# The output stage: transpose back, residual add, final layer norm and store, redistributed over the engines by quarter

A Trainium2 kernel in raw Bass, reviewed for correctness before it was run.

## The reference

~~~python
import numpy as np
import jax
import jax.numpy as jnp
def _softmax(x, axis=-1):
    return jax.nn.softmax(x, axis=axis)
def _gelu(x):
    return jax.nn.gelu(x, approximate=True)
def _silu(x):
    return jax.nn.silu(x)
def _sigmoid(x):
    return jax.nn.sigmoid(x)
def _layernorm(x, axis=-1, eps=1e-05):
    m = jnp.mean(x, axis=axis, keepdims=True)
    v = jnp.var(x, axis=axis, keepdims=True)
    return (x - m) / jnp.sqrt(v + eps)
def _scatter_add(tgt, idx, src, axis=0):
    return tgt.at[idx].add(src)
def _segment_sum(src, seg, n):
    return jax.ops.segment_sum(src, seg, n)
kernel_name = 'mk_adj_resnorm_d4_adj_r2_a3e782'
def setup_inputs(seed: int=0):
    np.random.seed(seed)
    _w = jnp.asarray
    def _rec_inputs():
        import jax
        import jax.numpy as jnp
        _gk = jax.random.key(seed)
        x = -0.0003929 + 0.9999 * jax.random.normal(jax.random.fold_in(_gk, 1), (64, 128, 128), jnp.float32)
        _a = jax.random.bernoulli(jax.random.fold_in(_gk, 2), 0.03125, (128, 128))
        _a = jnp.logical_or(_a, jnp.swapaxes(_a, -1, -2))
        _a = jnp.logical_or(_a, jnp.eye(128, dtype=bool))
        _af = _a.astype(jnp.float32)
        _af = _af * jax.random.uniform(jax.random.fold_in(_gk, 3), (128, 128), jnp.float32, 0.05, 1)
        adj = _af
        return (x, adj)
    x, adj = _rec_inputs()
    def _L0_gnn_setup():
        import jax, jax.numpy as jnp
        import numpy as np
        EPS = 1e-05
        def _batchnorm(x, gamma, beta):
            mu = jnp.mean(x, axis=0)
            var = jnp.var(x, axis=0)
            return (x - mu) * jax.lax.rsqrt(var + EPS) * gamma + beta
        key = jax.random.key(seed)
        ks = jax.random.split(key, 4)
        b, n, d, h, o = (32, 1024, 128, 256, 128)
        features = jax.random.normal(ks[0], (b, n, d), dtype=jnp.float32)
        A = jax.random.uniform(ks[1], (n, n), dtype=jnp.float32)
        lim1 = float(np.sqrt(6.0 / (d + h)))
        W1 = jax.random.uniform(ks[2], (h, d), minval=-lim1, maxval=lim1, dtype=jnp.float32)
        b1 = jnp.zeros((h,), jnp.float32)
        lim2 = float(np.sqrt(6.0 / (h + o)))
        W2 = jax.random.uniform(ks[3], (o, h), minval=-lim2, maxval=lim2, dtype=jnp.float32)
        b2 = jnp.zeros((o,), jnp.float32)
        g1 = jnp.ones((h,), jnp.float32)
        be1 = jnp.zeros((h,), jnp.float32)
        g2 = jnp.ones((o,), jnp.float32)
        be2 = jnp.zeros((o,), jnp.float32)
        return {'features': features, 'A': A, 'W1': W1, 'b1': b1, 'g1': g1, 'be1': be1, 'W2': W2, 'b2': b2, 'g2': g2, 'be2': be2}
    _L0_gnn_all = _L0_gnn_setup()
    _L0_gnn_in = {k: v for k, v in _L0_gnn_all.items() if k in ('W1', 'b1', 'g1', 'be1', 'W2', 'b2', 'g2', 'be2')}
    del _L0_gnn_all
    def _L1_gnn_setup():
        import jax, jax.numpy as jnp
        import numpy as np
        B, N, D_IN, HID, D_OUT = (64, 512, 128, 128, 128)
        key = jax.random.key(seed)
        kf, ka, kw1, kw2 = jax.random.split(key, 4)
        features = jax.random.normal(kf, (B, N, D_IN), dtype=jnp.float32)
        A = jax.random.uniform(ka, (N, N), dtype=jnp.float32)
        A = 0.5 * (A + A.T)
        lim1 = float(np.sqrt(6.0 / (D_IN + HID)))
        lim2 = float(np.sqrt(6.0 / (HID + D_OUT)))
        W1 = jax.random.uniform(kw1, (D_IN, HID), minval=-lim1, maxval=lim1, dtype=jnp.float32)
        b1 = jnp.zeros((HID,), jnp.float32)
        W2 = jax.random.uniform(kw2, (HID, D_OUT), minval=-lim2, maxval=lim2, dtype=jnp.float32)
        b2 = jnp.zeros((D_OUT,), jnp.float32)
        return {'features': features, 'A': A, 'W1': W1, 'b1': b1, 'W2': W2, 'b2': b2}
    _L1_gnn_all = _L1_gnn_setup()
    _L1_gnn_in = {k: v for k, v in _L1_gnn_all.items() if k in ('W1', 'b1', 'W2', 'b2')}
    del _L1_gnn_all
    def _L2_gnn_setup():
        import jax, jax.numpy as jnp
        import numpy as np
        BT, N, D, HEADS, E = (512, 64, 128, 4, 256)
        LRELU_SLOPE = 0.2
        EPS = 1e-08
        key = jax.random.key(seed)
        ks = jax.random.split(key, 8)
        d = D
        return {'H': jax.random.normal(ks[0], (BT, N, d), jnp.float32), 'W_lin': jax.random.normal(ks[1], (d, d), jnp.float32) / np.sqrt(d).astype(np.float32), 'W_val': jax.random.normal(ks[2], (d, d), jnp.float32) / np.sqrt(d).astype(np.float32), 'a': jax.random.normal(ks[3], (HEADS, d // HEADS), jnp.float32), 'W_out': jax.random.normal(ks[4], (d, d), jnp.float32) / np.sqrt(d).astype(np.float32), 'A0': jax.random.uniform(ks[5], (N, N), jnp.float32), 'src': jax.random.randint(ks[6], (E,), 0, N, jnp.int32), 'dst': jax.random.randint(ks[7], (E,), 0, N, jnp.int32)}
    _L2_gnn_all = _L2_gnn_setup()
    _L2_gnn_in = {k: v for k, v in _L2_gnn_all.items() if k in ('W_lin', 'W_val', 'a', 'W_out', 'src', 'dst')}
    del _L2_gnn_all
    def _L3_gnn_setup():
        import jax, jax.numpy as jnp
        import numpy as np
        B, T, D, H = (64, 1024, 128, 128)
        MAX_SKIP = 4
        def _lstm_last(Wih, Whh, bih, bhh, xs):
            N, _, Hd = xs.shape
            bias = bih + bhh
            def step(carry, x_t):
                h, c = carry
                g = x_t @ Wih.T + h @ Whh.T + bias
                i, f, gg, o = jnp.split(g, 4, axis=-1)
                c = jax.nn.sigmoid(f) * c + jax.nn.sigmoid(i) * jnp.tanh(gg)
                h = jax.nn.sigmoid(o) * jnp.tanh(c)
                return ((h, c), None)
            init = (jnp.zeros((N, Hd), xs.dtype), jnp.zeros((N, Hd), xs.dtype))
            (h_last, _), _ = jax.lax.scan(step, init, jnp.swapaxes(xs, 0, 1))
            return h_last
        key = jax.random.key(seed)
        ks = jax.random.split(key, 8)
        s = 0.05
        x = jax.random.normal(ks[0], (B, T, D), jnp.float32)
        adj = jax.random.uniform(ks[1], (T, T), jnp.float32) / T
        Wg0 = jax.random.normal(ks[2], (D, H), jnp.float32) * s
        bg0 = jnp.zeros((H,), jnp.float32)
        Wg1 = jax.random.normal(ks[3], (H, H), jnp.float32) * s
        bg1 = jnp.zeros((H,), jnp.float32)
        Wih = jax.random.normal(ks[4], (MAX_SKIP, 4 * H, H), jnp.float32) * s
        Whh = jax.random.normal(ks[5], (MAX_SKIP, 4 * H, H), jnp.float32) * s
        bih = jax.random.normal(ks[6], (MAX_SKIP, 4 * H), jnp.float32) * s
        bhh = jax.random.normal(ks[7], (MAX_SKIP, 4 * H), jnp.float32) * s
        return dict(x=x, adj=adj, Wg0=Wg0, bg0=bg0, Wg1=Wg1, bg1=bg1, Wih=Wih, Whh=Whh, bih=bih, bhh=bhh)
    _L3_gnn_all = _L3_gnn_setup()
    _L3_gnn_in = {k: v for k, v in _L3_gnn_all.items() if k in ('Wg0', 'bg0', 'Wg1', 'bg1', 'Wih', 'Whh', 'bih', 'bhh')}
    del _L3_gnn_all
    return {'x': x, 'adj': adj, 'L0_gnn_W1': _L0_gnn_in['W1'], 'L0_gnn_b1': _L0_gnn_in['b1'], 'L0_gnn_g1': _L0_gnn_in['g1'], 'L0_gnn_be1': _L0_gnn_in['be1'], 'L0_gnn_W2': _L0_gnn_in['W2'], 'L0_gnn_b2': _L0_gnn_in['b2'], 'L0_gnn_g2': _L0_gnn_in['g2'], 'L0_gnn_be2': _L0_gnn_in['be2'], 'L1_gnn_W1': _L1_gnn_in['W1'], 'L1_gnn_b1': _L1_gnn_in['b1'], 'L1_gnn_W2': _L1_gnn_in['W2'], 'L1_gnn_b2': _L1_gnn_in['b2'], 'L2_gnn_W_lin': _L2_gnn_in['W_lin'], 'L2_gnn_W_val': _L2_gnn_in['W_val'], 'L2_gnn_a': _L2_gnn_in['a'], 'L2_gnn_W_out': _L2_gnn_in['W_out'], 'L2_gnn_src': _L2_gnn_in['src'], 'L2_gnn_dst': _L2_gnn_in['dst'], 'L3_gnn_Wg0': _L3_gnn_in['Wg0'], 'L3_gnn_bg0': _L3_gnn_in['bg0'], 'L3_gnn_Wg1': _L3_gnn_in['Wg1'], 'L3_gnn_bg1': _L3_gnn_in['bg1'], 'L3_gnn_Wih': _L3_gnn_in['Wih'], 'L3_gnn_Whh': _L3_gnn_in['Whh'], 'L3_gnn_bih': _L3_gnn_in['bih'], 'L3_gnn_bhh': _L3_gnn_in['bhh']}
def reference(x, adj, L0_gnn_W1, L0_gnn_b1, L0_gnn_g1, L0_gnn_be1, L0_gnn_W2, L0_gnn_b2, L0_gnn_g2, L0_gnn_be2, L1_gnn_W1, L1_gnn_b1, L1_gnn_W2, L1_gnn_b2, L2_gnn_W_lin, L2_gnn_W_val, L2_gnn_a, L2_gnn_W_out, L2_gnn_src, L2_gnn_dst, L3_gnn_Wg0, L3_gnn_bg0, L3_gnn_Wg1, L3_gnn_bg1, L3_gnn_Wih, L3_gnn_Whh, L3_gnn_bih, L3_gnn_bhh):
    import jax
    import jax.numpy as jnp
    def _L0_gnn_ref(features, A, W1, b1, g1, be1, W2, b2, g2, be2):
        import jax, jax.numpy as jnp
        import numpy as np
        EPS = 1e-05
        def _batchnorm(x, gamma, beta):
            mu = jnp.mean(x, axis=0)
            var = jnp.var(x, axis=0)
            return (x - mu) * jax.lax.rsqrt(var + EPS) * gamma + beta
        b, n, d = features.shape
        A_norm = A + jnp.eye(n, dtype=A.dtype)
        deg = jnp.sum(A_norm, axis=0) + jnp.sum(A_norm, axis=1) - jnp.diagonal(A_norm)
        dinv = jax.lax.rsqrt(deg)
        A_hat = A_norm * dinv[:, None] * dinv[None, :]
        agg = jnp.einsum('nm,bmd->bnd', A_hat, features)
        x = agg.reshape(-1, d)
        h = jax.nn.relu(_batchnorm(x @ W1.T + b1, g1, be1))
        out = h @ W2.T + b2
        out = _batchnorm(out, g2, be2)
        return out.reshape(b, n, -1)
    def _L1_gnn_ref(features, A, W1, b1, W2, b2):
        import jax, jax.numpy as jnp
        import numpy as np
        B, N, D_IN, HID, D_OUT = (64, 512, 128, 128, 128)
        deg = jnp.sum(A, axis=0) + jnp.sum(A, axis=1) - jnp.diagonal(A)
        d_inv_sqrt = jnp.where(deg > 0, jax.lax.rsqrt(deg), 0.0)
        L = jnp.diag(deg) - A
        L_norm = d_inv_sqrt[:, None] * L * d_inv_sqrt[None, :]
        _, U = jnp.linalg.eigh(L_norm)
        agg = jnp.einsum('mn,bnd->bmd', U.T, features)
        h = jax.nn.relu(agg @ W1 + b1)
        out = h @ W2 + b2
        return jnp.einsum('nm,bmd->bnd', U, out)
    def _L2_gnn_ref(H, W_lin, W_val, a, W_out, A0, src, dst):
        import jax, jax.numpy as jnp
        import numpy as np
        BT, N, D, HEADS, E = (512, 64, 128, 4, 256)
        LRELU_SLOPE = 0.2
        EPS = 1e-08
        bt, n, d = H.shape
        h, dh = a.shape
        Xq = (H @ W_lin.T).reshape(bt, n, h, dh)
        Xv = (H @ W_val.T).reshape(bt, n, h, dh)
        Qs = Xq[:, src]
        Kt = Xq[:, dst]
        e = jnp.einsum('behd,hd->beh', jax.nn.leaky_relu(Qs + Kt, LRELU_SLOPE), a)
        e = e + jnp.log(A0[src, dst] + EPS)[None, :, None]
        e_t = e.transpose(1, 0, 2)
        m = jax.ops.segment_max(e_t, src, num_segments=n)
        ex = jnp.exp(e_t - m[src])
        denom = jax.ops.segment_sum(ex, src, num_segments=n)
        attn = ex / denom[src]
        Vt = Xv[:, dst].transpose(1, 0, 2, 3)
        Y = jax.ops.segment_sum(attn[..., None] * Vt, src, num_segments=n)
        Y = Y.transpose(1, 0, 2, 3).reshape(bt, n, d)
        return Y @ W_out.T
    def _L3_gnn_ref(x, adj, Wg0, bg0, Wg1, bg1, Wih, Whh, bih, bhh):
        import jax, jax.numpy as jnp
        import numpy as np
        B, T, D, H = (64, 1024, 128, 128)
        MAX_SKIP = 4
        def _lstm_last(Wih, Whh, bih, bhh, xs):
            N, _, Hd = xs.shape
            bias = bih + bhh
            def step(carry, x_t):
                h, c = carry
                g = x_t @ Wih.T + h @ Whh.T + bias
                i, f, gg, o = jnp.split(g, 4, axis=-1)
                c = jax.nn.sigmoid(f) * c + jax.nn.sigmoid(i) * jnp.tanh(gg)
                h = jax.nn.sigmoid(o) * jnp.tanh(c)
                return ((h, c), None)
            init = (jnp.zeros((N, Hd), xs.dtype), jnp.zeros((N, Hd), xs.dtype))
            (h_last, _), _ = jax.lax.scan(step, init, jnp.swapaxes(xs, 0, 1))
            return h_last
        h = jax.nn.relu(jnp.einsum('ts,bsh->bth', adj, x @ Wg0 + bg0))
        h = jax.nn.relu(jnp.einsum('ts,bsh->bth', adj, h @ Wg1 + bg1))
        Bv, Tv, Hd = h.shape
        for p in range(1, MAX_SKIP + 1):
            nw = Tv // p
            wins = h[:, :nw * p, :].reshape(Bv * nw, p, Hd)
            last = _lstm_last(Wih[p - 1], Whh[p - 1], bih[p - 1], bhh[p - 1], wins)
            idx = jnp.arange(nw) * p + (p - 1)
            h = h.at[:, idx, :].set(last.reshape(Bv, nw, Hd))
        return h
    x = _layernorm(x + _L0_gnn_ref(x, adj, L0_gnn_W1, L0_gnn_b1, L0_gnn_g1, L0_gnn_be1, L0_gnn_W2, L0_gnn_b2, L0_gnn_g2, L0_gnn_be2), axis=-1)
    x = _layernorm(x + _L1_gnn_ref(x, adj, L1_gnn_W1, L1_gnn_b1, L1_gnn_W2, L1_gnn_b2), axis=-1)
    x = _layernorm(x + _L2_gnn_ref(x, L2_gnn_W_lin, L2_gnn_W_val, L2_gnn_a, L2_gnn_W_out, adj, L2_gnn_src, L2_gnn_dst), axis=-1)
    x = _layernorm(x + _L3_gnn_ref(x, adj, L3_gnn_Wg0, L3_gnn_bg0, L3_gnn_Wg1, L3_gnn_bg1, L3_gnn_Wih, L3_gnn_Whh, L3_gnn_bih, L3_gnn_bhh), axis=-1)
    return x
_drawn_inputs = setup_inputs
def setup_inputs(seed=0):
    import zlib
    import numpy as np
    out = dict(_drawn_inputs(seed))
    spreads = {'L0_gnn_b1': (0.0, 0.8),
     'L0_gnn_g1': (1.0, 0.2),
     'L0_gnn_be1': (0.0, 0.1),
     'L0_gnn_b2': (0.0, 0.8),
     'L0_gnn_g2': (1.0, 0.2),
     'L0_gnn_be2': (0.0, 0.1),
     'L1_gnn_b1': (0.0, 0.1),
     'L1_gnn_b2': (0.0, 0.1),
     'L3_gnn_bg0': (0.0, 0.1),
     'L3_gnn_bg1': (0.0, 0.347)}
    factors = {'L3_gnn_Whh': 8.0, 'L3_gnn_bih': 2.927, 'L3_gnn_bhh': 2.954}
    for name, (base, spread) in spreads.items():
        noise = np.random.default_rng([zlib.crc32(name.encode()), seed]).standard_normal(out[name].shape)
        drawn = base * np.exp(spread * noise) if base else spread * noise
        out[name] = jnp.asarray(drawn.astype(out[name].dtype))
    for name, factor in factors.items():
        out[name] = (out[name] * factor).astype(out[name].dtype)
    return out
~~~

## The kernel before

This version passed the check below.

Parts that the change does not touch are left out, as marked.

~~~python
from contextlib import ExitStack
import numpy as np
import concourse.bass as bass
from concourse import mybir
from concourse.alu_op_type import AluOpType as ALU
FP = mybir.dt.float32
ACT = mybir.ActivationFunctionType
AX = mybir.AxisListType
B, N, D = 64, 128, 128
HID = 256
E = 256
HEADS = 4
DH = D // HEADS
SKIPS = 4
TPG = 4
GW = TPG * D
G = B // TPG
NC0 = HID // 128
EPS = 1e-5
SLOPE = 0.2
COLS = ["b1a", "b1b", "g1a", "g1b", "be1a", "be1b", "b2", "g2", "be2", "l1b1", "l1b2", "bg0", "bg1", "att"]
COL = {name: k for k, name in enumerate(COLS)}
BIH = len(COLS)
BHH = BIH + 4 * SKIPS
NCOL = BHH + 4 * SKIPS
MATS = ["w1a", "w1b", "w2a", "w2b", "l1w1", "l1w2", "wlin", "wval", "wout", "wg0", "wg1"]
MAT = {name: k * 128 for k, name in enumerate(MATS)}
PROBES = 15
PASSES = 3
MID = N // 2
ROUNDS = 2
CUT = 16
DEFLATE = 2.0 * np.sqrt(2.0) / (8.0 * 2.0 ** -24)
TINY = 1e-30
FAR = 1e30
FIRST = 8
SECOND = FIRST + 3 * G + 3
TURN = SECOND + 2 * G + 2
assert TURN + G < N - 2
UNIT_B = {1: 4, 2: 8, 3: 8, 4: 16}
GATE_FN = [ACT.Sigmoid, ACT.Sigmoid, ACT.Tanh, ACT.Sigmoid]
def steps(eng, step, lag):
    head = lag + 2 + lag % 2
    for s in range(head):
        step(s, s % 2)
    with eng.Fori(head, G - 1, 2) as s:
        step(s, 0)
        step(s + 1, 1)
    for s in range(G, G + lag):
        step(s, s % 2)
def on(s, lag):
    return not isinstance(s, int) or 0 <= s - lag < G
def since(g, n):
    return not isinstance(g, int) or g >= n
def build(nc, x, adj, adj_t, cols, mats, wih, whh, edges, out, stop=99):
    ctx = ExitStack()
    with ctx:
        def sb(name, *shape, dt=FP):
            return ctx.enter_context(nc.sbuf_tensor(name, [N, *shape], dt))
        def sem(name):
            return ctx.enter_context(nc.semaphore(name))
        bank = [ctx.enter_context(nc.psum_tensor(f"bank{k}", [128, 512], FP)) for k in range(8)]
        X = sb("X", B * D)
        H = sb("H", NC0 * B * N)
        V2 = H[:, 0:B * D]
        HT = H[:, B * D:2 * B * D]
        OT = sb("OT", B * N)
# ... lines 68 to 85 left out
        A = sb("A", N)
        QT = sb("QT", N)
        VB = sb("VB", N)
        VV = [VB, sb("VC", N)]
        WW = sb("WW", N)
        rowb = sb("rowb", N)
        WB = sb("WB", N)
# ... lines 93 to 105 left out
        zup = sb("zup", N)
        Z = sb("Z", N)
        gam = sb("gam", N)
        sg = sb("sg", 96)
        ZT = sb("ZT", N)
        U = sb("U", N)
        UT = sb("UT", N)
        buf = [[sb(f"buf{k}{h}", GW) for h in range(2)] for k in range(3)]
        feed = [sb(f"feed{h}", GW) for h in range(2)]
        wide = [sb(f"wide{h}", 2 * GW) for h in range(2)]
        st0 = sb("st0", NC0, G, 6)
        st1 = sb("st1", G, 6)
        stx = sb("stx", B, 6)
        mean = sb("mean", B)
        rstd = sb("rstd", B)
        lnt = sb("lnt", 4, B)
        bnp = sb("bnp", 16)
        b2b = sb("b2b", D)
        B0 = sb("B0", D)
        B1T = sb("B1T", N)
        ef = sb("ef", 16)
        key_row = HT[:, 0:E]
        perm = HT[:, E:3 * E].rearrange("p (c e) -> p c e", c=2)
        seg = sb("seg", E)
        src_hot = sb("src_hot", E)
        dst_hot = sb("dst_hot", E)
        both = sb("both", E)
        srcT = sb("srcT", 2, N)
        log_adj = sb("log_adj", E)
        same_f = sb("same_f", E)
        same_b = sb("same_b", E)
# ... lines 137 to 155 left out
        s_t, s_zero = sem("t_ready"), sem("p_zeroed")
        s_xturn, s_flag, s_pp = sem("x_turned"), sem("flags_ready"), sem("p_for_scalar")
        s_xrow, s_prow, s_wcol = sem("x_row_ready"), sem("p_row_ready"), sem("p_column_ready")
        s_vcol, s_vq, s_qt = sem("vcol_ready"), sem("v_qt_done"), sem("qt_updated")
        s_act, s_acta = sem("act_done"), sem("act_asked")
        def stage_sems(prefix, names):
            return {n: sem(f"{prefix}_{n}") for n in names.split()}
        a0 = stage_sems("l0a", "agg agg_copied hid hid_copied")
        c0 = stage_sems("l0c", "relu mm copied")
        d0 = stage_sems("l0d", "affine tr added")
        f1 = stage_sems("l1", "normed fed agg agg_copied hid hid_relu val val_copied res added")
        g2 = stage_sems("l2a", "normed fed tr tr_copied proj q_copied v_copied gath gath_copied lrelu logit logit_copied")
        h2 = stage_sems("l2b", "vals weighted agg agg_copied res added")
        k3 = stage_sems("l3a", "normed fed agg agg_copied lin lin_biased lin_relu agg2 agg2_copied lin2 lin2_biased lin2_relu")
        m3 = stage_sems("lstm", "gates gates_read cell tanh_cell h prod")
        o3 = stage_sems("out", "fed tr added normed")
        block = ctx.enter_context(nc.Block())
        def tile(t, g, k):
            return t[:, bass.ds(g * GW + k * D, D)]
        def group(t, g):
            return t[:, bass.ds(g * GW, GW)]
        def m(name):
            return mat[:, MAT[name]:MAT[name] + 128]
        def c(name):
            return col[:, COL[name]:COL[name] + 1]
        def sc(j):
            return sm[:, j:j + 1]
        RS, CS, DG, T0, DEG, DEG1, DC, DC1, POS, POS1, _, _, SQ, SQ1, DI, DI1, NT, NT1 = range(18)
        SIG, NRM2, SGN, LIVE, DEN, NEGC, PCOL, KDOT, VCOL, WCOL, NV, NW, TWOS = range(20, 33)
        NCV1, BETA = range(33, 35)
        DEAD = 47
# ... lines 187 to 196 left out
            n = UNIT_B[w] * (N // w)
            return t[:, 0:n].rearrange("p (b v) -> p b v", b=UNIT_B[w])
        @block.sync
        def _(sp):
            sp.dma_start(adj_sb[:, :], adj).then_inc(s_adj, 16)
            sp.dma_start(adjT_sb[:, :], adj_t).then_inc(s_adj, 16)
            sp.dma_start(col[:, :], cols).then_inc(s_mat, 16)
            sp.dma_start(mat[:, :], mats).then_inc(s_mat, 16)
            for k in range(4):
                b0, b1 = k * B // 4, (k + 1) * B // 4
                sp.dma_start(X[:, b0 * D:b1 * D].rearrange("p (b d) -> p b d", d=D),
                             x[b0:b1].rearrange("b n d -> n b d")).then_inc(s_x, 16)
            sp.dma_start(edge_i[:, :], edges).then_inc(s_w, 16)
            sp.dma_start(wih_sb[:, :, :], wih).then_inc(s_w, 16)
            sp.dma_start(whh_sb[:, :, :], whh).then_inc(s_w, 16)
            with sp.Fori(0, G) as g:
                sp.wait_ge(o3["normed"], g + 1)
                sp.dma_start(out[bass.ds(g * TPG, TPG)].rearrange("b n d -> n b d"),
                             group(X, g).rearrange("p (b d) -> p b d", d=D)).then_inc(s_store, 16)
            sp.wait_ge(s_store, 16 * G)
        @block.gpsimd
        def _(pool):
            gp = nc.gpsimd
            gp.memset(identw[:, :], 0.0).then_inc(s_const, 1)
            gp.memset(ones[:, :], 1.0).then_inc(s_const, 1)
            gp.memset(head_mask[:, :], 1.0).then_inc(s_const, 1)
            pool.wait_ge(s_const, 3)
            gp.affine_select(out=identw[:, :], in_=identw[:, :], compare_op=ALU.not_equal, fill=1.0, base=1,
                             pattern=[[-1, N + 2]], channel_multiplier=1).then_inc(s_const, 1)
            gp.affine_select(out=head_mask[:, :], in_=head_mask[:, :], compare_op=ALU.is_ge, fill=0.0, base=0,
                             pattern=[[-DH, HEADS]], channel_multiplier=1).then_inc(s_const, 1)
            pool.wait_ge(s_const, 5)
            gp.affine_select(out=head_mask[:, :], in_=head_mask[:, :], compare_op=ALU.is_ge, fill=0.0, base=DH - 1,
                             pattern=[[DH, HEADS]], channel_multiplier=-1).then_inc(s_const, 1)
            gp.iota(probe_idx[:, :], pattern=[[1, PROBES]], base=1, channel_multiplier=0,
# ... lines 232 to 236 left out
            gp.iota(edge_idx[:, :], pattern=[[1, E]], base=0, channel_multiplier=0,
                    allow_small_or_imprecise_dtypes=True).then_inc(s_const, 1)
            def feeder(src, ready, fed, used):
                def step(s, par):
                    if on(s, 0):
                        g = s
                        if ready is not None:
                            pool.wait_ge(ready, g + 1)
                        if since(g, 2):
                            pool.wait_ge(used, g - 1)
                        gp.tensor_copy(feed[par][:, :], group(src, g)).then_inc(fed, 1)
                steps(pool, step, 0)
            for k in range(N - 2):
                pool.wait_ge(s_sq, k + 2)
                gp.tensor_scalar(lives[:, k + 1:k + 2], sc(SIG), TINY, None, ALU.is_gt)
                gp.tensor_scalar(sc(DEAD), sc(SIG), TINY, FAR, ALU.is_le, ALU.mult).then_inc(s_flag, 1)
            if stop > 0:
                feeder(X, f1["normed"], f1["fed"], f1["agg"])
            if stop > 1:
                pool.wait_ge(f1["agg"], G)
                feeder(X, g2["normed"], g2["fed"], g2["tr"])
            if stop > 2:
                pool.wait_ge(g2["tr"], G)
                feeder(X, k3["normed"], k3["fed"], k3["agg"])
                pool.wait_ge(k3["agg"], G)
                pool.wait_ge(m3["h"], done)
                feeder(HT, None, o3["fed"], o3["tr"])
        CONSTS = 10
        @block.vector
        def _(dve):
            v = nc.vector
            n = [0]
            pes, sqs, acts = [0], [0], [0]
            def did(ins):
                n[0] += 1
                ins.then_inc(s_vec, 1)
                return n[0]
            def link(ins):
                dve.wait_ge(s_vec, did(ins))
            def from_pe():
                pes[0] += 1
                dve.wait_ge(s_pe, pes[0])
# ... lines 279 to 281 left out
            def from_act():
                acts[0] += 1
                dve.wait_ge(s_act, acts[0])
            def absolute(o, i):
                return v.scalar_tensor_tensor(out=o, in0=i, scalar=-1.0, in1=i, op0=ALU.mult, op1=ALU.max)
            def dot(o, a, b, tmp):
                return v.scalar_tensor_tensor(out=tmp, in0=a, scalar=1.0, in1=b, op0=ALU.mult, op1=ALU.mult,
                                              accum_out=o)
            def axpy(o, a, s, b):
                return v.scalar_tensor_tensor(out=o, in0=a, scalar=s, in1=b, op0=ALU.mult, op1=ALU.add)
            dve.wait_ge(s_adj, 32)
# ... lines 293 to 318 left out
            v.scalar_tensor_tensor(out=A[:, :], in0=A[:, :], scalar=sc(DI), in1=bank[0][:, 0:N],
                                   op0=ALU.mult, op1=ALU.mult).then_inc(s_row, 1)
            def need(count):
                dve.wait_ge(s_vec, count)
            def finish_batch(stats, k, gamma, beta, width):
                for j, st in enumerate(stats):
                    link(v.bn_aggr(bnp[:, 8 + 2 * j:10 + 2 * j], st))
                mv = bnp[:, 8:8 + 2 * width].rearrange("p (j t) -> p j t", t=2)
                v.tensor_scalar(bnp[:, 12:12 + width], mv[:, :, 1], EPS, None, ALU.add).then_inc(s_acta, 1)
                from_act()
                link(v.reciprocal(bnp[:, 12:12 + width], bnp[:, 14:14 + width]))
                link(v.tensor_tensor(bnp[:, k:k + width], gamma, bnp[:, 12:12 + width], ALU.mult))
                link(v.tensor_tensor(bnp[:, 12:12 + width], mv[:, :, 0], bnp[:, k:k + width], ALU.mult))
                v.tensor_tensor(bnp[:, k + width:k + 2 * width], beta, bnp[:, 12:12 + width],
                                ALU.subtract).then_inc(s_acta, 1)
            def l0_first(k):
                if k == FIRST:
# ... lines 336 to 354 left out
                if 0 <= g < G:
                    dve.wait_ge(d0["tr"], g + 1)
                    v.tensor_tensor(X[:, g * GW:(g + 1) * GW], bank[3 + g % 2][:, :], X[:, g * GW:(g + 1) * GW],
                                    ALU.add).then_inc(d0["added"], 1)
            def l0_second(k):
                g = k - TURN - 1
                if 0 <= g < G:
                    dve.wait_ge(d0["added"], g + 1)
                    for i in range(TPG):
                        v.bn_stats(stx[:, g * TPG + i, :], X[:, (g * TPG + i) * D:(g * TPG + i + 1) * D])
# ... lines 365 to 372 left out
            need(sig)
            axpy(sc(NRM2), VV[0][:, 1:2], VV[0][:, 1:2], sc(SIG)).then_inc(s_sq, 1)
            need(n[0])
            from_sqrt()
            v.tensor_tensor(off[:, 1:2], sc(TWOS), sc(SGN), ALU.mult).then_inc(s_t, 1)
            for k in range(N - 2):
# ... lines 379 to 383 left out
                if k:
                    dve.wait_ge(s_vq, k)
                axpy(sc(VCOL), ident[:, k + 1:k + 2], off[:, k + 1:k + 2], bank[1][:, 0:1]).then_inc(s_vcol, 1)
                v1 = did(v.tensor_tensor(a1, off[:, k + 1:k + 2], a1, ALU.add))
                if k:
# ... lines 389 to 393 left out
                if k:
                    axpy(QT[:, :], bank[2][:, 0:N], sc(NV), QT[:, :]).then_inc(s_qt, 1)
                l0_first(k)
                need(den)
# ... lines 398 to 418 left out
                if k < N - 3:
                    need(beta)
                    axpy(vn[:, J1], vv[:, J1], sc(BETA), vn[:, J1]).then_inc(s_xrow, 1)
                need(nw)
                nw = did(axpy(sc(NW), sc(NV), sc(KDOT), sc(NW)))
                if k < N - 3:
# ... lines 425 to 427 left out
                    need(sig)
                    axpy(sc(NRM2), b1, b1, sc(SIG)).then_inc(s_sq, 1)
                need(nw)
                upd = did(axpy(A[:, J], vv[:, J], sc(NW), A[:, J]))
# ... lines 432 to 434 left out
                need(upd)
                axpy(A[:, J], WB[:, J], sc(NV), A[:, J]).then_inc(s_row, 1)
            dve.wait_ge(s_vq, N - 2)
            axpy(QT[:, :], bank[2][:, 0:N], sc(NV), QT[:, :]).then_inc(s_qt, 1)
# ... lines 439 to 603 left out
            link(v.tensor_scalar(dst_hot[:, :], bank[1][:, 0:E], part_idx[:, 0:1], None, ALU.is_equal))
            v.tensor_tensor(both[:, :], src_hot[:, :], dst_hot[:, :], ALU.add).then_inc(s_ask, 1)
            did(v.tensor_tensor(same_f[:, 1:E], seg[:, 1:E], seg[:, 0:E - 1], ALU.is_equal))
            did(v.memset(same_f[:, 0:1], 0.0))
            did(v.tensor_tensor(same_b[:, 0:E - 1], seg[:, 1:E], seg[:, 0:E - 1], ALU.is_equal))
            link(v.memset(same_b[:, E - 1:E], 0.0))
            did(v.tensor_scalar(far_f[:, :], same_f[:, :], 1.0, FAR, ALU.subtract, ALU.mult))
            link(v.tensor_scalar(far_b[:, :], same_b[:, :], 1.0, FAR, ALU.subtract, ALU.mult))
            from_pe()
            did(v.tensor_copy(srcT[:, 0, :], bank[1][:, 0:N]))
            did(v.tensor_copy(srcT[:, 1, :], bank[1][:, N:2 * N]))
            v.tensor_tensor(key_row, bank[0][:, 0:E], dst_hot[:, :], ALU.mult).then_inc(s_ask, 1)
            from_pe()
            v.tensor_scalar(log_adj[:, :], bank[0][:, 0:E], 1e-8, None, ALU.add).then_inc(s_acta, 1)
            from_act()
            def finish_norm():
                me, mo, qe, qo = stx[:, :, 1], stx[:, :, 4], stx[:, :, 2], stx[:, :, 5]
                did(v.tensor_tensor(lnt[:, 0, :], me, mo, ALU.subtract))
                did(v.tensor_tensor(mean[:, :], me, mo, ALU.add))
                link(v.tensor_tensor(lnt[:, 1, :], qe, qo, ALU.add))
                did(v.tensor_tensor(lnt[:, 0, :], lnt[:, 0, :], lnt[:, 0, :], ALU.mult))
                did(v.tensor_scalar(mean[:, :], mean[:, :], 0.5, None, ALU.mult))
                link(v.tensor_scalar(lnt[:, 1, :], lnt[:, 1, :], 1.0 / D, EPS, ALU.mult, ALU.add))
                axpy(lnt[:, 2, :], lnt[:, 0, :], 0.25, lnt[:, 1, :]).then_inc(s_acta, 1)
                from_act()
                link(v.reciprocal(rstd[:, :], lnt[:, 3, :]))
            def normalise(g, signal):
                for k in range(TPG):
                    b = g * TPG + k
                    ins = v.tensor_scalar(tile(X, g, k), tile(X, g, k), mean[:, bass.ds(b, 1)],
                                          rstd[:, bass.ds(b, 1)], ALU.subtract, ALU.mult)
                ins.then_inc(signal, 1)
            def add_and_stats(g, src, ready, signal):
                dve.wait_ge(ready, g + 1)
                v.tensor_tensor(group(X, g), src, group(X, g), ALU.add).then_inc(signal, 1)
                dve.wait_ge(signal, g + 1)
                for k in range(TPG):
                    v.bn_stats(stx[:, bass.ds(g * TPG + k, 1), :], tile(X, g, k))
            link(v.memset(sg[:, 95:96], 0.0))
            finish_norm()
            if stop <= 0:
# ... lines 645 to 693 left out
            link(v.memset(sg[:, 95:96], 0.0))
            v.memset(sg[:, 94:95], 0.0).then_inc(s_ask, 1)
            from_pe()
            for k in range(2):
# ... lines 698 to 703 left out
            link(v.tensor_tensor(scf[:, :, :], scf[:, :, :], scb[:, :, :], ALU.max))
            v.tensor_tensor(le[:, :, :], le[:, :, :], scf[:, :, :], ALU.subtract).then_inc(s_acta, 1)
            from_act()
            for k in range(2):
# ... lines 708 to 717 left out
            def step(s, par):
                if on(s, 0):
                    g = s
                    dve.wait_ge(h2["vals"], g + 1)
                    if since(g, 2):
                        dve.wait_ge(h2["agg"], g - 1)
                    for k in range(2):
                        ins = v.tensor_tensor(
# ... lines 726 to 735 left out
            if stop <= 2:
                for g in range(G):
                    normalise(g, o3["normed"])
                return
            def biased(dst, src, bias):
                return v.tensor_tensor(dst.rearrange("p (b d) -> p b d", d=D), src.rearrange("p (b d) -> p b d", d=D),
                                       bias[:, :].unsqueeze(1).to_broadcast([N, TPG, D]), ALU.add)
            def step(s, par):
# ... lines 744 to 751 left out
                if on(s, 4):
                    g = s - 4
                    dve.wait_ge(k3["lin2"], g + 1)
                    biased(group(HT, g), bank[3][:, :], B1T).then_inc(k3["lin2_biased"], 1)
            steps(dve, step, 4)
            for w, nb, pairs, first in LSTM:
                def body(pair):
                    for i in range(w):
                        for h in range(2):
                            u = pair * 2 * w + first + 2 * i + h
                            gt, ce = cut2(gate[h], w), cut(cell[h], w)
                            dve.wait_ge(m3["gates_read"], u + 1)
                            if i:
                                v.tensor_tensor(cut(fc[h], w), gt[1], ce, ALU.mult).then_inc(m3["prod"], 1)
                                v.tensor_tensor(gt[0], gt[0], gt[2], ALU.mult).then_inc(m3["prod"], 1)
                                dve.wait_ge(m3["prod"], 2 * (pair * 2 * (w - 1) + prods + 2 * (i - 1) + h + 1))
                                v.tensor_tensor(ce, cut(fc[h], w), gt[0], ALU.add).then_inc(m3["cell"], 1)
                            else:
                                v.tensor_tensor(ce, gt[0], gt[2], ALU.mult).then_inc(m3["cell"], 1)
                        for h in range(2):
                            u = pair * 2 * w + first + 2 * i + h
                            gt = cut2(gate[h], w)
                            dve.wait_ge(m3["tanh_cell"], u + 1)
                            dst = cut(hprev[h], w) if i < w - 1 else win(w, (pair * 2 + h) * nb, w - 1)
                            v.tensor_tensor(dst, gt[3], cut(tcel[h], w), ALU.mult).then_inc(m3["h"], 1)
                prods = sum(p * 2 * (x - 1) for x, _, p, _ in LSTM if x < w)
                cut2 = lambda t, w: [cut(t[:, j, :], w) for j in range(4)]
                body(0)
                with dve.Fori(1, pairs) as pair:
                    body(pair)
            def step(s, par):
                if on(s, 0):
                    add_and_stats(s, bank[par][:, :], o3["tr"], o3["added"])
            steps(dve, step, 0)
            link(v.memset(sg[:, 95:96], 0.0))
            finish_norm()
            with dve.Fori(0, G) as g:
                normalise(g, o3["normed"])
        @block.scalar
        def _(act):
            a = nc.scalar
            asked = [0]
            def ask():
                asked[0] += 1
                act.wait_ge(s_acta, asked[0])
            act.wait_ge(s_sq, 1)
            a.activation(sm[:, SQ:SQ + 2], sm[:, DC:DC + 2], ACT.Sqrt).then_inc(s_sqr, 1)
            def l0_norm(k):
                if k == SECOND - 2:
                    ask()
                    a.activation(bnp[:, 14:16], bnp[:, 12:14], ACT.Sqrt).then_inc(s_act, 1)
                    ask()
                if k == TURN - 1:
                    ask()
                    a.activation(bnp[:, 14:15], bnp[:, 12:13], ACT.Sqrt).then_inc(s_act, 1)
                    ask()
            def l0(k):
                s = k - FIRST - 1
                if 0 <= s < 3 * G:
                    g, j = s // 3, s % 3 - 1
                    if j < 0:
                        act.wait_ge(a0["agg"], g + 1)
                        if g:
                            act.wait_ge(a0["hid"], 2 * g)
                        a.activation(buf[0][0][:, :], bank[3][:, :], ACT.Copy).then_inc(a0["agg_copied"], 1)
                    else:
                        act.wait_ge(a0["hid"], 2 * g + j + 1)
                        a.activation(H[:, g * GW + j * B * N:g * GW + j * B * N + GW], bank[4 + j][:, :], ACT.Identity,
                                     bias=col[:, COL["b1a"] + j:COL["b1a"] + j + 1]).then_inc(a0["hid_copied"], 1)
                s = k - SECOND + 2
                if 0 <= s < 2 * G:
# ... lines 823 to 833 left out
                if 0 <= g < G:
                    if g >= 2:
                        act.wait_ge(d0["tr"], g - 1)
                    a.activation(buf[0][g % 2][:, :], OT[:, g * GW:(g + 1) * GW], ACT.Identity, scale=bnp[:, 4:5],
                                 bias=bnp[:, 5:6]).then_inc(d0["affine"], 1)
            for k in range(N - 1):
                act.wait_ge(s_sq, k + 2)
                a.activation(sc(TWOS), sc(NRM2), ACT.Sqrt, scale=4.0).then_inc(s_sqr, 1)
                if k < N - 2:
                    act.wait_ge(s_spread, k + 1)
# ... lines 844 to 850 left out
            ask()
            a.activation(log_adj[:, :], log_adj[:, :], ACT.Ln).then_inc(s_act, 1)
            def norm_sqrt():
                ask()
                a.activation(lnt[:, 3, :], lnt[:, 2, :], ACT.Sqrt).then_inc(s_act, 1)
            norm_sqrt()
            if stop <= 0:
                return
            def step(s, par):
                if on(s, 1):
                    g = s - 1
                    q = (par - 1) % 2
                    act.wait_ge(f1["agg"], g + 1)
                    if since(g, 2):
                        act.wait_ge(f1["hid"], g - 1)
# ... lines 866 to 877 left out
            def step(s, par):
                if on(s, 1):
                    g = s - 1
                    q = (par - 1) % 2
                    act.wait_ge(g2["tr"], g + 1)
                    if since(g, 2):
                        act.wait_ge(g2["proj"], g - 1)
# ... lines 885 to 899 left out
            ask()
            a.activation(pr[:, :, :], le[:, :, :], ACT.Exp).then_inc(s_act, 1)
            def step(s, par):
                if on(s, 1):
                    g = s - 1
                    q = (par - 1) % 2
                    act.wait_ge(h2["agg"], g + 1)
                    if since(g, 2):
                        act.wait_ge(h2["res"], g - 1)
# ... lines 909 to 913 left out
            def step(s, par):
                if on(s, 1):
                    g = s - 1
                    q = (par - 1) % 2
                    act.wait_ge(k3["agg"], g + 1)
                    if since(g, 2):
                        act.wait_ge(k3["lin"], g - 1)
# ... lines 921 to 932 left out
                if on(s, 4):
                    g = s - 4
                    act.wait_ge(k3["lin2_biased"], g + 1)
                    a.activation(group(HT, g), group(HT, g), ACT.Relu).then_inc(k3["lin2_relu"], 1)
            steps(act, step, 4)
            for w, nb, pairs, first in LSTM:
                def body(pair, fresh):
                    for i in range(w):
                        for h in range(2):
                            u = pair * 2 * w + first + 2 * i + h
                            act.wait_ge(m3["gates"], u + 1)
                            if not (fresh and i == 0 and w == 1):
                                act.wait_ge(m3["h"], u - 1)
                            for j in (0, 2, 3) if i == 0 else (0, 2, 1, 3):
                                ins = a.activation(cut(gate[h][:, j, :], w), cut(bank[4 * h + j], w), GATE_FN[j],
                                                   bias=bsum[:, 4 * (w - 1) + j:4 * (w - 1) + j + 1])
                            ins.then_inc(m3["gates_read"], 1)
                        for h in range(2):
                            u = pair * 2 * w + first + 2 * i + h
                            act.wait_ge(m3["cell"], u + 1)
                            a.activation(cut(tcel[h], w), cut(cell[h], w), ACT.Tanh).then_inc(m3["tanh_cell"], 1)
                body(0, True)
                with act.Fori(1, pairs) as pair:
                    body(pair, False)
            norm_sqrt()
        @block.tensor
        def _(pe):
            t = nc.tensor
            asked = [0]
            def ask():
                asked[0] += 1
                pe.wait_ge(s_ask, asked[0])
            def spread(dst, column, sel):
                return t.matmul(dst, column.to_broadcast([N, N]), sel, start=True, stop=True)
            def turn(dst, src):
                return t.transpose(dst, src, ident)
            def row_to_col(dst, rows):
                return t.transpose(dst, rows[0:1, :], ident[0:1, 0:1])
            def turn_col(dst, column):
                return t.transpose(dst, column.to_broadcast([N, N]), ident)
# ... lines 973 to 975 left out
            def l0(k, half):
# ... lines 977 to 1011 left out
                if 0 <= g < G:
                    if half == 0:
                        pe.wait_ge(d0["affine"], g + 1)
                        if g >= 2:
                            pe.wait_ge(d0["added"], g - 1)
                    done = d0["tr"]
                    for i in (2 * half, 2 * half + 1):
                        ins = turn(bank[3 + g % 2][:, i * N:(i + 1) * N], buf[0][g % 2][:, i * N:(i + 1) * N])
                if half == 1 and done is not None:
                    ins.then_inc(done, 1)
            pe.wait_ge(s_row, 1)
            spread(bank[0][:, 1:N], identw[:, 1:2], A[:, 1:N]).then_inc(s_pe, 1)
            pe.wait_ge(s_xrow, 1)
            row_to_col(bank[1][:, 0:1], VV[0]).then_inc(s_xturn, 1)
            for k in range(N - 2):
                J = slice(k + 1, N)
# ... lines 1028 to 1056 left out
            ask()
            turn(bank[0][:, 0:N], Z[:, :]).then_inc(s_pe, 1)
            ask()
            t.matmul(bank[0][:, 0:N], QT[:, :], ZT[:, :], start=True, stop=True)
# ... lines 1061 to 1081 left out
            t.matmul(bank[0][:, 0:E], ones[:, :], key_row, start=True, stop=True).then_inc(s_pe, 1)
            pe.wait_ge(s_acta, 5)
            pe.wait_ge(d0["added"], G)
            if stop <= 0:
                return
            def step(s, par):
                if on(s, 1):
                    g = s - 1
                    q = (par - 1) % 2
                    pe.wait_ge(f1["fed"], g + 1)
                    if since(g, 1):
                        pe.wait_ge(f1["agg_copied"], g)
                    for k in range(TPG):
                        ins = t.matmul(bank[0][:, k * N:(k + 1) * N], feed[q][:, k * D:(k + 1) * D], U[:, :], start=True, stop=True)
                    ins.then_inc(f1["agg"], 1)
                if on(s, 2):
                    g = s - 2
# ... lines 1099 to 1112 left out
                if on(s, 4):
                    g = s - 4
                    pe.wait_ge(f1["val_copied"], g + 1)
                    if since(g, 1):
                        pe.wait_ge(f1["added"], g)
                    t.matmul(bank[6][:, :], UT[:, :], buf[2][par][:, :], start=True, stop=True).then_inc(f1["res"], 1)
            steps(pe, step, 4)
            if stop <= 1:
                return
            def step(s, par):
                if on(s, 1):
                    g = s - 1
                    q = (par - 1) % 2
                    pe.wait_ge(g2["fed"], g + 1)
                    if since(g, 1):
                        pe.wait_ge(g2["tr_copied"], g)
                    for k in range(TPG):
                        ins = turn(bank[0][:, k * N:(k + 1) * N], feed[q][:, k * D:(k + 1) * D])
                    ins.then_inc(g2["tr"], 1)
                if on(s, 2):
                    g = s - 2
# ... lines 1134 to 1175 left out
            def step(s, par):
# ... lines 1177 to 1184 left out
                if on(s, 1):
# ... lines 1186 to 1190 left out
                    for k in range(TPG):
                        for ch in range(2):
                            ins = t.matmul(bank[2][:, k * N:(k + 1) * N],
                                           wide[q][:, ch * GW + k * D:ch * GW + (k + 1) * D], srcT[:, ch, :],
                                           start=(ch == 0), stop=(ch == 1))
                    ins.then_inc(h2["agg"], 1)
                if on(s, 2):
                    g = s - 2
                    pe.wait_ge(h2["agg_copied"], g + 1)
                    if since(g, 1):
                        pe.wait_ge(h2["added"], g)
                    for k in range(TPG):
                        ins = t.matmul(bank[4][:, k * D:(k + 1) * D], buf[0][par][:, k * N:(k + 1) * N], m("wout"),
# ... lines 1204 to 1208 left out
            def step(s, par):
                if on(s, 1):
                    g = s - 1
                    q = (par - 1) % 2
                    pe.wait_ge(k3["fed"], g + 1)
                    if since(g, 1):
                        pe.wait_ge(k3["agg_copied"], g)
                    for k in range(TPG):
                        ins = t.matmul(bank[0][:, k * N:(k + 1) * N], feed[q][:, k * D:(k + 1) * D], adjT_sb[:, :],
                                       start=True, stop=True)
                    ins.then_inc(k3["agg"], 1)
                if on(s, 2):
                    g = s - 2
# ... lines 1222 to 1247 left out
            for w, nb, pairs, first in LSTM:
                def body(pair, fresh):
                    for i in range(w):
                        for h in range(2):
                            u = pair * 2 * w + first + 2 * i + h
                            if not (fresh and i == 0 and w == 1):
                                pe.wait_ge(m3["gates_read"], u - 1)
                            if i:
                                pe.wait_ge(m3["h"], u - 1)
                            elif fresh and w > 1:
                                pe.wait_ge(m3["h"], first - 2 * (w - 1))
                            elif w > 1:
                                pe.wait_ge(m3["h"], first)
                            for j in (0, 2, 3) if i == 0 else (0, 2, 1, 3):
                                o = cut(bank[4 * h + j], w)
                                ins = t.matmul(o, wih_sb[:, w - 1, j * D:(j + 1) * D],
                                               win(w, (pair * 2 + h) * nb, i), start=True, stop=(i == 0))
                                if i:
                                    ins = t.matmul(o, whh_sb[:, w - 1, j * D:(j + 1) * D], cut(hprev[h], w),
                                                   start=False, stop=True)
                            ins.then_inc(m3["gates"], 1)
                body(0, True)
                with pe.Fori(1, pairs) as pair:
                    body(pair, False)
            def step(s, par):
                if on(s, 0):
                    g = s
                    if since(g, 2):
                        pe.wait_ge(o3["added"], g - 1)
                    pe.wait_ge(o3["fed"], g + 1)
                    for k in range(TPG):
                        ins = turn(bank[par][:, k * N:(k + 1) * N], feed[par][:, k * N:(k + 1) * N])
                    ins.then_inc(o3["tr"], 1)
            steps(pe, step, 0)
def kernel(**inputs):
    import numpy as _np
    import concourse.bacc as _bacc
    from concourse import mybir as _mybir
    from concourse.bass_utils import run_bass_kernel_spmd as _run
    nc = _bacc.Bacc("TRN2", target_bir_lowering=False, num_devices=1)
    arrays = layout(**inputs)
    args = {k: nc.dram_tensor(k, a.shape, _mybir.dt.from_np(a.dtype), kind="ExternalInput").ap()
            for k, a in arrays.items()}
    out = nc.dram_tensor("out", (B, N, D), _mybir.dt.float32, kind="ExternalOutput").ap()
    build(nc, **args, out=out)
    r = _run(nc, [arrays], core_ids=[0])
    return r.results[0]["out"]
def layout(**a):
    a = {k: np.asarray(v) for k, v in a.items()}
# ... lines 1297 to 1316 left out
~~~

## The change

The last stage drops the GpSimd copy of `HT`: TensorE transposes straight from `HT` into all eight PSUM banks in rotation. VectorE adds each group into `X`, takes its statistics, and finishes the norm for each quarter of the batches instead of once at the end. ScalarE then normalises that quarter as `rstd*x + shift` while VectorE goes on with the next, and Sync stores each group as it is ready. VectorE normalises the last `TAIL = 2` groups itself, so that the tail is shared between two engines.

~~~diff
--- before.py
+++ after.py
@@ -36,8 +36,9 @@
 FIRST = 8
 SECOND = FIRST + 3 * G + 3
 TURN = SECOND + 2 * G + 2
 assert TURN + G < N - 2
+TAIL = 2
 UNIT_B = {1: 4, 2: 8, 3: 8, 4: 16}
 GATE_FN = [ACT.Sigmoid, ACT.Sigmoid, ACT.Tanh, ACT.Sigmoid]
 def steps(eng, step, lag):
     head = lag + 2 + lag % 2
@@ -117,8 +118,9 @@
         st1 = sb("st1", G, 6)
         stx = sb("stx", B, 6)
         mean = sb("mean", B)
         rstd = sb("rstd", B)
+        shift = gam[:, 0:B]
         lnt = sb("lnt", 4, B)
         bnp = sb("bnp", 16)
         b2b = sb("b2b", D)
         B0 = sb("B0", D)
@@ -167,9 +169,9 @@
         g2 = stage_sems("l2a", "normed fed tr tr_copied proj q_copied v_copied gath gath_copied lrelu logit logit_copied")
         h2 = stage_sems("l2b", "vals weighted agg agg_copied res added")
         k3 = stage_sems("l3a", "normed fed agg agg_copied lin lin_biased lin_relu agg2 agg2_copied lin2 lin2_biased lin2_relu")
         m3 = stage_sems("lstm", "gates gates_read cell tanh_cell h prod")
-        o3 = stage_sems("out", "fed tr added normed")
+        o3 = stage_sems("out", "tr added scaled normed last")
         block = ctx.enter_context(nc.Block())
         def tile(t, g, k):
             return t[:, bass.ds(g * GW + k * D, D)]
         def group(t, g):
@@ -208,12 +210,16 @@
                              x[b0:b1].rearrange("b n d -> n b d")).then_inc(s_x, 16)
             sp.dma_start(edge_i[:, :], edges).then_inc(s_w, 16)
             sp.dma_start(wih_sb[:, :, :], wih).then_inc(s_w, 16)
             sp.dma_start(whh_sb[:, :, :], whh).then_inc(s_w, 16)
-            with sp.Fori(0, G) as g:
-                sp.wait_ge(o3["normed"], g + 1)
+            def store(g, normed, count):
+                sp.wait_ge(normed, count)
                 sp.dma_start(out[bass.ds(g * TPG, TPG)].rearrange("b n d -> n b d"),
                              group(X, g).rearrange("p (b d) -> p b d", d=D)).then_inc(s_store, 16)
+            with sp.Fori(0, G - TAIL) as g:
+                store(g, o3["normed"], g + 1)
+            for g in range(G - TAIL, G):
+                store(g, o3["last"], g - (G - TAIL) + 1)
             sp.wait_ge(s_store, 16 * G)
         @block.gpsimd
         def _(pool):
             gp = nc.gpsimd
@@ -257,11 +263,8 @@
                 feeder(X, g2["normed"], g2["fed"], g2["tr"])
             if stop > 2:
                 pool.wait_ge(g2["tr"], G)
                 feeder(X, k3["normed"], k3["fed"], k3["agg"])
-                pool.wait_ge(k3["agg"], G)
-                pool.wait_ge(m3["h"], done)
-                feeder(HT, None, o3["fed"], o3["tr"])
         CONSTS = 10
         @block.vector
         def _(dve):
             v = nc.vector
@@ -615,19 +618,19 @@
             v.tensor_tensor(key_row, bank[0][:, 0:E], dst_hot[:, :], ALU.mult).then_inc(s_ask, 1)
             from_pe()
             v.tensor_scalar(log_adj[:, :], bank[0][:, 0:E], 1e-8, None, ALU.add).then_inc(s_acta, 1)
             from_act()
-            def finish_norm():
-                me, mo, qe, qo = stx[:, :, 1], stx[:, :, 4], stx[:, :, 2], stx[:, :, 5]
-                did(v.tensor_tensor(lnt[:, 0, :], me, mo, ALU.subtract))
-                did(v.tensor_tensor(mean[:, :], me, mo, ALU.add))
-                link(v.tensor_tensor(lnt[:, 1, :], qe, qo, ALU.add))
-                did(v.tensor_tensor(lnt[:, 0, :], lnt[:, 0, :], lnt[:, 0, :], ALU.mult))
-                did(v.tensor_scalar(mean[:, :], mean[:, :], 0.5, None, ALU.mult))
-                link(v.tensor_scalar(lnt[:, 1, :], lnt[:, 1, :], 1.0 / D, EPS, ALU.mult, ALU.add))
-                axpy(lnt[:, 2, :], lnt[:, 0, :], 0.25, lnt[:, 1, :]).then_inc(s_acta, 1)
+            def finish_norm(Q=slice(0, B)):
+                me, mo, qe, qo = stx[:, Q, 1], stx[:, Q, 4], stx[:, Q, 2], stx[:, Q, 5]
+                did(v.tensor_tensor(lnt[:, 0, Q], me, mo, ALU.subtract))
+                did(v.tensor_tensor(mean[:, Q], me, mo, ALU.add))
+                link(v.tensor_tensor(lnt[:, 1, Q], qe, qo, ALU.add))
+                did(v.tensor_tensor(lnt[:, 0, Q], lnt[:, 0, Q], lnt[:, 0, Q], ALU.mult))
+                did(v.tensor_scalar(mean[:, Q], mean[:, Q], 0.5, None, ALU.mult))
+                link(v.tensor_scalar(lnt[:, 1, Q], lnt[:, 1, Q], 1.0 / D, EPS, ALU.mult, ALU.add))
+                axpy(lnt[:, 2, Q], lnt[:, 0, Q], 0.25, lnt[:, 1, Q]).then_inc(s_acta, 1)
                 from_act()
-                link(v.reciprocal(rstd[:, :], lnt[:, 3, :]))
+                link(v.reciprocal(rstd[:, Q], lnt[:, 3, Q]))
             def normalise(g, signal):
                 for k in range(TPG):
                     b = g * TPG + k
                     ins = v.tensor_scalar(tile(X, g, k), tile(X, g, k), mean[:, bass.ds(b, 1)],
@@ -778,16 +781,24 @@
                 cut2 = lambda t, w: [cut(t[:, j, :], w) for j in range(4)]
                 body(0)
                 with dve.Fori(1, pairs) as pair:
                     body(pair)
-            def step(s, par):
-                if on(s, 0):
-                    add_and_stats(s, bank[par][:, :], o3["tr"], o3["added"])
-            steps(dve, step, 0)
-            link(v.memset(sg[:, 95:96], 0.0))
-            finish_norm()
-            with dve.Fori(0, G) as g:
-                normalise(g, o3["normed"])
+            for g in range(G):
+                w = slice(g * GW, (g + 1) * GW)
+                dve.wait_ge(o3["tr"], g + 1)
+                v.tensor_tensor(X[:, w], bank[g % 8][:, :], X[:, w], ALU.add).then_inc(o3["added"], 1)
+                dve.wait_ge(o3["added"], g + 1)
+                for k in range(TPG):
+                    b = g * TPG + k
+                    last = did(v.bn_stats(stx[:, b, :], X[:, b * D:(b + 1) * D]))
+                if g % (G // 4) == G // 4 - 1:
+                    need(last)
+                    Q = slice((g + 1 - G // 4) * TPG, (g + 1) * TPG)
+                    finish_norm(Q)
+                    v.scalar_tensor_tensor(out=shift[:, Q], in0=mean[:, Q], scalar=-1.0, in1=rstd[:, Q],
+                                           op0=ALU.mult, op1=ALU.mult).then_inc(o3["scaled"], 1)
+            for g in range(G - TAIL, G):
+                normalise(g, o3["last"])
         @block.scalar
         def _(act):
             a = nc.scalar
             asked = [0]
@@ -953,9 +964,18 @@
                             a.activation(cut(tcel[h], w), cut(cell[h], w), ACT.Tanh).then_inc(m3["tanh_cell"], 1)
                 body(0, True)
                 with act.Fori(1, pairs) as pair:
                     body(pair, False)
-            norm_sqrt()
+            for q in range(4):
+                Q = slice(q * B // 4, (q + 1) * B // 4)
+                ask()
+                a.activation(lnt[:, 3, Q], lnt[:, 2, Q], ACT.Sqrt).then_inc(s_act, 1)
+                act.wait_ge(o3["scaled"], q + 1)
+                for g in range(q * G // 4, min((q + 1) * G // 4, G - TAIL)):
+                    for b in range(g * TPG, (g + 1) * TPG):
+                        ins = a.activation(X[:, b * D:(b + 1) * D], X[:, b * D:(b + 1) * D], ACT.Identity,
+                                           scale=rstd[:, b:b + 1], bias=shift[:, b:b + 1])
+                    ins.then_inc(o3["normed"], 1)
         @block.tensor
         def _(pe):
             t = nc.tensor
             asked = [0]
@@ -1268,18 +1288,17 @@
                             ins.then_inc(m3["gates"], 1)
                 body(0, True)
                 with pe.Fori(1, pairs) as pair:
                     body(pair, False)
-            def step(s, par):
-                if on(s, 0):
-                    g = s
-                    if since(g, 2):
-                        pe.wait_ge(o3["added"], g - 1)
-                    pe.wait_ge(o3["fed"], g + 1)
-                    for k in range(TPG):
-                        ins = turn(bank[par][:, k * N:(k + 1) * N], feed[par][:, k * N:(k + 1) * N])
-                    ins.then_inc(o3["tr"], 1)
-            steps(pe, step, 0)
+            pe.wait_ge(m3["gates_read"], done)
+            pe.wait_ge(m3["h"], done)
+            for g in range(G):
+                if g >= 8:
+                    pe.wait_ge(o3["added"], g - 7)
+                for k in range(TPG):
+                    b = g * TPG + k
+                    ins = turn(bank[g % 8][:, k * N:(k + 1) * N], HT[:, b * N:(b + 1) * N])
+                ins.then_inc(o3["tr"], 1)
 def kernel(**inputs):
     import numpy as _np
     import concourse.bacc as _bacc
     from concourse import mybir as _mybir
~~~

## The check

The check is the build for the chip, then a run in the instruction-level simulator with its race detector on. The run must end, and the outputs must be finite and agree with the reference within bounds. The ways it can end:

A. it passes
B. a data race: two accesses to the same memory (SBUF, PSUM or DRAM) that nothing orders, a PSUM bank conflict among them
C. a semaphore race: a wait that different increments can meet, or an increment or clear that is not ordered with a wait and can change what the wait sees
D. deadlock or hang: instructions wait on each other for ever, whether the build finds the cycle, the simulator stops, or the run times out
E. NaN or inf turns up in an output or on the way
F. wrong values: finite, but they differ from the reference by more than the check allows
G. a read of memory that was never written or still holds another tile's data, or an access out of bounds
H. the build refuses the kernel: no space, an operand or instruction that the hardware rules do not allow, or a check of the builder such as low-precision accumulation
I. the chip stops the program with an error

## The review, before the run

The numbers used are G = 16, TPG = 4, GW = 512 and TAIL = 2. A quarter is 4 groups, or 16 batches.

**PSUM banks.** The LSTM used all eight banks (`bank[4 * h + j]`), written by TensorE and read by ScalarE. The new stage starts with `pe.wait_ge(m3["gates_read"], done)`. That semaphore rises once per unit, after the unit's last gate activation. The unit counts are 16 + 16 + 24 + 16 = 72, which should be `done`; the removed GpSimd code waited for `m3["h"]` with the same name. The `done` in TensorE's `l0` is local to that nested function, so it does not shadow the outer one.

Bank reuse is guarded by `pe.wait_ge(o3["added"], g - 7)`. Group 8 needs a count of 1, which is group 0 out of bank 0. Group 15 needs 8, which is group 7 out of bank 7. VectorE reads a bank only after `o3["tr"] >= g + 1`. ScalarE no longer touches PSUM here.

**HT.** The last writer is VectorE's `h` product, ordered by `pe.wait_ge(m3["h"], done)`. The slice `HT[:, b * N:(b + 1) * N]` holds the same bytes that the old feed copy took, since b*N = g*GW + k*N.

**X.** VectorE adds in place, waits on its own `added`, and runs `bn_stats` with a counted increment each. `need(last)` then covers both the statistics and the end of the reads of X. ScalarE rewrites X only after `o3["scaled"] >= q + 1`. That increment comes from an instruction issued after those waits, so the add and the `bn_stats` reads are behind it. Meanwhile VectorE works on later groups, which are disjoint columns. Groups 14 and 15 are touched by VectorE alone.

**mean, rstd, lnt, shift.** In `finish_norm(Q)` the `link` calls keep the old order, and each quarter has its own columns. `mean` is complete before the `lnt[:, 1, Q]` link returns, and `rstd` is linked. So `shift = -mean*rstd` reads finished data, and ScalarE reads `rstd` and `shift` after `scaled`. VectorE's later writes go to other columns.

**Aliasing.** `shift = gam[:, 0:B]` borrows a [128,128] tensor grouped with the eigenvector workspace. Its other uses lie in parts not shown, so this is the place that deserves the least trust. The first write of `shift` follows `o3["tr"]`, which follows every LSTM gate read and every `h`. Any user from an earlier stage is therefore finished, and nothing visible after that point needs `gam`.

**Semaphore counts.**
- `s_acta` and `s_act` get four matched handshakes, one per quarter, in the same order on both engines.
- `normed` gets 4 + 4 + 4 + 2 = 14 increments, from `min((q + 1) * G // 4, G - TAIL)`. Sync's loop waits for 1 to 14.
- `last` gets 2, and Sync waits for 1 and 2.
- `s_store` gets 16 stores of 16, against a wait for 256.
- `s_vec` still rises only through `did` in straight-line code, so the build-time counter matches.
- One semaphore is added net, and each new one has a single incrementing engine.

**Deadlock.** TensorE depends on VectorE only eight groups back. VectorE waits on ScalarE only for the square root of its own quarter. Before that, ScalarE waits only for earlier `scaled` values and for the `s_acta` increment that VectorE makes before it waits. Sync blocks nobody. There is no cycle.

**Operands.** `Identity` with [P,1] scale and bias is already used for `d0["affine"]`. Static `bass.ds` with integers is already used in the heads of `steps`. `stx[:, b, :]` as a `bn_stats` output is already used in `l0_second`. The local reuse of `w` in the VectorE code comes after the LSTM bodies are built.

**Numerics.** `rstd*x - mean*rstd` in fp32 is the same layer norm. The cancellation is mild, because the mean is not large beside the spread. The Trainium skill's page "ScalarE: Activation LUTs" describes scale and bias as one fused multiply-add and gives `identity` a budget of 1 ULP, so no table error of note enters.

Chances: A 92%, B 3%, C 1%, D 1%, E 0.5%, F 1%, G 0.5%, H 1%, I 0%.

Forecast: A.

## The result

The version passed the check.

## Which parts matter

Each of these was run through the same check:

- the change without its part at lines 782 to 789 (from `def step(s, par):`) of the kernel before: failed with a data race ("PsumBankConflict: PSUM bank conflict (core 0): DVE READ(bank0) and the earlier PE WRITE(bank0) both use PSUM bank 0, partitions 0-31, and nothing orders them: the earlier instruction is PE instruction #2450 and engine DVE is only synchronized with PE instructions through #2427. Two engines may not access one 2048-byte PSUM bank within the same 32-partition quadrant at the same time, reads included and whether or not their bytes overlap (here partitions 0-127 on PE and 0-127 on DVE): the bank is one single-ported RAM per partition and the hardware does no")

## Why

The riskiest place is the PSUM rotation, and one run bears on it. TensorE now transposes group g into `bank[g % 8]`, and VectorE adds the group with `v.tensor_tensor(X[:, w], bank[g % 8][:, :], X[:, w], ALU.add)` after `dve.wait_ge(o3["tr"], g + 1)`. The way back is `pe.wait_ge(o3["added"], g - 7)`. Group 8 returns to bank 0 only when group 0 has been added, and group 15 to bank 7 only when group 7 has been. So each bank passes between writer and reader by a count that names the right group.

That guard is sound only if the reader walks the banks in the same rotation. With the old VectorE loop left in place, the reader took `bank[par][:, :]`, which is bank 0 or 1, while TensorE used eight banks. For groups 2 to 7 and 10 to 15, VectorE then reads a bank that did not receive its group. Group 8 may overwrite bank 0 as soon as `added` is 1, while VectorE reads bank 0 for group 2 after waiting only for `tr` to reach 3. That run failed with "DVE READ(bank0) and the earlier PE WRITE(bank0) both use PSUM bank 0" and "nothing orders them".

The numbers fit this trip. In this stage only groups 0 and 8 write bank 0. If #2427 is the last transpose of group 2, the 20 transposes of groups 3 to 7 follow it, and #2450 falls among those of group 8. The message does not name the group, so this is an inference. The same build also lacked every increment of `scaled` and `last`, so it would have met a hang later; the bank conflict came first.

The other places hold by reading. No run with one of them alone removed is shown.

- The entry into the stage. `pe.wait_ge(m3["h"], done)` orders the reads of `HT` after VectorE's last write. It also covers ScalarE's gate reads of PSUM, because VectorE waits for `gates_read` of a unit before it raises `h` for that unit. The separate wait on `gates_read` therefore looks redundant (not run).
- The statistics. Each `bn_stats` is counted by `did`, and `need(last)` waits for all of them before `finish_norm(Q)` reads `stx`. Without that wait the reads of the quarter's last group would follow its writes on one engine with no semaphore between them (not run).
- The shared `X`. ScalarE overwrites a quarter only after `act.wait_ge(o3["scaled"], q + 1)`. VectorE raises `scaled` after the adds and statistics of that quarter have been waited for, and then works on other columns.
- The split of the tail. `min((q + 1) * G // 4, G - TAIL)` stops ScalarE at group 13, so VectorE alone normalises groups 14 and 15. A bound of 16 there would have two engines normalise the same columns (not run).
- The store counts. `normed` rises 14 times and `last` twice, each with one engine raising it. Sync waits for 1 to 14 and then for 1 and 2. One shared semaphore for both would have let VectorE's increments meet a wait meant for ScalarE (not run).
- Numerics. `rstd*x + shift` with `shift` equal to `-mean*rstd` is the same norm, and the outputs agreed with the reference within the bounds.

The evidence does not settle what else uses `gam`, which `shift` borrows, because those lines are left out. The pass shows that the race detector reported no unordered access there. No timing is shown, so nothing here says that the new split is faster.

## On a chip

The pass is a simulator result only; nothing shown ran on a chip. The Trainium skill's page "PSUM — Partial Sum Buffer" says that two engines on one bank and quadrant at once give an error and wrong data, so the bank hand-over must hold there under the chip's own timing too. The semaphore waits in the code are what carry it, and no measured speed is shown.

## The review in hindsight

The forecast was right. The step that decided it was the pairing of reader, writer and count: "Group 8 needs a count of 1, which is group 0 out of bank 0. Group 15 needs 8, which is group 7 out of bank 7." Together with "VectorE reads a bank only after `o3["tr"] >= g + 1`" this covers both directions of the hand-over. The run with the old VectorE loop kept shows that the change breaks here when VectorE's half of it is left out.

The review named `shift = gam[:, 0:B]` as the place to trust least. It closed the doubt by ordering the first write of `shift` behind `tr`, and so behind the whole LSTM. That argument stood, though the lines that use `gam` were not there to read.

One small point: the review gave the wait on `gates_read` as the guard of the LSTM's PSUM reads. The wait on `h` already implies it through VectorE's own wait, so the code is safe by two routes.

## What to carry to other kernels

When a change widens a PSUM rotation, check the bank index on both engines and the distance in the reuse wait together: an eight-bank writer with a wait of g - 7 is safe only for a reader that also walks eight banks. The run with the two-bank reader failed although its waits on `tr` and `added` were all present. A semaphore count orders the accesses only if it cannot be reached before the instruction that really used that bank has finished.
